# A change to a kernel

A Trainium2 kernel in Tile. Each change is traced through the code before it is run; then its result is given, and at the end why.

## The inputs

The reference program's inputs, by name, type and shape:

~~~text
x: float32 [64, 32, 512]
itok_B_0_15: int32 [64]
itok_B_6_15: int32 [64]
itok_Bx16_0_63: int32 [64, 16]
itok_B_207_1644: int32 [64]
L0_cond_weights: float32 [16, 32, 32]
L1_cond_base_weight: float32 [512, 512]
L1_cond_base_bias: float32 [512]
L1_cond_lora_A_w: float32 [32, 16, 512]
L1_cond_lora_B_w: float32 [32, 512, 16]
L2_cond_Wq: float32 [4096, 512]
L2_cond_Wk: float32 [1024, 512]
L2_cond_Wv: float32 [1024, 512]
L2_cond_Wo: float32 [512, 4096]
L2_cond_q_norm_w: float32 [128]
L2_cond_k_norm_w: float32 [128]
L2_cond_k_cache: float32 [64, 32, 8, 128]
L2_cond_v_cache: float32 [64, 32, 8, 128]
L3_cond_weights: float32 [16, 32, 32]
~~~

## The kernel

This version passes the check below. Parts that the changes do not touch are left out, as marked.

~~~python
import math
from contextlib import ExitStack
import numpy as np
import concourse.bass as bass
import concourse.tile as tile
from concourse import mybir
from concourse._compat import with_exitstack
from concourse.masks import make_identity
F32 = mybir.dt.float32
I32 = mybir.dt.int32
AF = mybir.ActivationFunctionType
ALU = mybir.AluOpType
AX = mybir.AxisListType
PSUM = bass.MemoryType.PSUM
# ... lines 15 to 23 left out
P = 128
B, S, HID = 64, 32, 512
NT = B * S // P
NB = P // S
NC = HID // P
D = 128
HK, REP = 8, 4
NPAIR = HK // 2
NG = 2
KG = HK // NG
L = 512
LA = L + S
PAGES, PSIZE = 64, 32
NPP = L // PSIZE
# ... lines 38 to 71 left out
):
    nc = tc.nc
    def across(ap, n):
        return bass.AP(tensor=ap.tensor, offset=ap.offset, ap=[[0, P], [1, n]])
# ... lines 76 to 84 left out
    wpool = ctx.enter_context(tc.tile_pool(name="weights", bufs=1))
# ... lines 86 to 90 left out
    same = const.tile([P, P], F32, name="same")
# ... lines 92 to 116 left out
    table = ints_sb[:, I_TABLE : I_TABLE + B * NC]
# ... lines 118 to 132 left out
    w_sb = {}
    def load_kv_weights(g, kind, i, queue=nc.sync):
        if i == 0:
            w_sb[kind] = wpool.tile(
                [P, NC, KG * D], F32, name=f"w{'kv'[kind]}{g}", tag=f"w{kind}"
            )
        queue.dma_start(
            out=w_sb[kind][:, :, i * 2 * D : (i + 1) * 2 * D],
            in_=wkv[2 * g + i][:, :, kind * 2 * D : (kind + 1) * 2 * D],
        )
    def load_q_weights(g, k, i, queue=nc.sync):
        if i == 0:
            w_sb["q", k] = wpool.tile([P, NC, REP * D], F32, name=f"wq{g}_{k}", tag=f"w{2 + k}")
        part = slice(i * NC // 2, (i + 1) * NC // 2)
        queue.dma_start(out=w_sb["q", k][:, part], in_=wq[KG * g + k][:, part])
    def load_o_weights(k, i, queue=nc.sync):
        if i == 0:
            tag = f"w{(1, 0, 2, 3, 4, 5, 6, 7)[k]}"
            w_sb["o", k] = wpool.tile([P, REP, HID], F32, name=f"wo{k}", tag=tag)
        part = slice(i * REP // 2, (i + 1) * REP // 2)
        queue.dma_start(out=w_sb["o", k][:, part], in_=wo[k][:, part])
    x_dram = [dram.tile([P, HID], F32, name=f"x_{t}") for t in range(NT)]
    xT_dram = [dram.tile([P, NC, P], F32, name=f"xT_{t}") for t in range(NT)]
    xS_dram = [dram.tile([P, 2, NC, P], F32, name=f"xS_{p}") for p in range(NT // 2)]
    rot_dram = [dram.tile([P, 4, D], F32, name=f"rot_{t}") for t in range(NT)]
    kT_dram = [dram.tile([PAGES, D, KG * PSIZE], F32, name=f"kT_{g}") for g in range(NG)]
    v_dram = [dram.tile([PAGES * PSIZE, KG * D], F32, name=f"v_{g}") for g in range(NG)]
    vn_dram = [
        [dram.tile([P, KG * D], F32, name=f"vn_{g}_{t}") for t in range(NT)] for g in range(NG)
    ]
    o_dram = [
        [dram.tile([P, KG * REP, P], F32, name=f"o_{g}_{t}") for t in range(NT)] for g in range(NG)
    ]
    with ExitStack() as l2:
        proj = ExitStack()
        proj_pool = proj.enter_context(tc.tile_pool(name="proj", bufs=1, side="right"))
        first = ExitStack()
        first_pool = first.enter_context(tc.tile_pool(name="first", bufs=1, side="right"))
        start = ExitStack()
        start_pool = start.enter_context(tc.tile_pool(name="start", bufs=1, side="right"))
        front_pool = l2.enter_context(tc.tile_pool(name="front", bufs=1))
        ps_s = l2.enter_context(tc.tile_pool(name="ps_s", bufs=1, space=PSUM))
        ps_t = l2.enter_context(tc.tile_pool(name="ps_t", bufs=1, space=PSUM))
        ps_m = l2.enter_context(tc.tile_pool(name="ps_m", bufs=1, space=PSUM))
        ps_a = first.enter_context(tc.tile_pool(name="ps_a", bufs=1, space=PSUM))
        room = {}
# ... lines 179 to 181 left out
        steps = [(g, t) for g in range(NG) for t in range(NT)]
        units = [(s, j) for s in range(len(steps)) for j in range(NB)]
        lo, hi = slice(0, NC // 2), slice(NC // 2, NC)
        class Turn:
            def __init__(self, g, c, pool, bufs):
                self.g, self.c, self.pool, self.bufs = g, c, pool, bufs
                self.first = 2 * g * PAGES * PSIZE + c * P
                self.rows = pool.tile([P, 2, 2 * D], F32, name="page_rows", bufs=bufs[0])
                nc.sync.dma_start(out=self.rows, in_=self.cached(0))
            def cached(self, what):
                return bass.AP(
                    tensor=kv_cache.tensor,
                    offset=kv_cache.offset + self.first * 4 * D + what * 2 * D,
                    ap=[[4 * D, P], [PAGES * PSIZE * 4 * D, 2], [1, 2 * D]],
                )
            def turn(self):
                if self.g:
                    self.ps = room["o"].tile([P, HID], F32, name="pageT_ps", tag="o3")
                else:
                    self.ps = ps_s.tile([P, 2 * HID], F32, name="s_ps")
                for k in range(KG):
                    nc.tensor.transpose(
                        self.ps[:, k * P : (k + 1) * P],
# ... lines 205 to 207 left out
            def keep(self):
                self.turned = self.pool.tile(
                    [P, 4, KG, PSIZE], F32, name="page_T", bufs=self.bufs[1]
                )
                nc.scalar.copy(
                    self.turned, self.ps[:, :HID].rearrange("d (k p s) -> d p k s", k=KG, p=4)
                )
            def store(self):
# ... lines 216 to 225 left out
        def angles():
            raw_of = {}
            for name, src in (("q", q_norm), ("k", k_norm)):
                raw_of[name] = start_pool.tile([P, 2, D // 2], F32, name=f"{name}_raw")
                nc.sync.dma_start(
                    out=raw_of[name].rearrange("p a b -> p (a b)"), in_=across(src, D)
                )
            freq = start_pool.tile([P, D // 2], F32, name="freq")
            nc.sync.dma_start(out=freq, in_=across(inv_freq, D // 2))
# ... lines 235 to 240 left out
            trig = w_sb["trig"] = wpool.tile([P, 2, NT, D // 2], F32, name="trig", tag="w8")
            first_two = wpool.tile([P, 2, NT, D // 2], F32, name="angles", tag="w6")
            last_two = wpool.tile([P, 2, n], F32, name="rests", tag="w7")
# ... lines 244 to 264 left out
            nc.vector.tensor_scalar(turns, turns, ROUND, None, ALU.subtract)
# ... lines 266 to 279 left out
            for name, scale in (("q", -SCALE * ROOT), ("k", ROOT)):
                raw = raw_of[name]
                for what in ("cos", "sin"):
                    norm_w[name, what] = start_pool.tile(
                        [P, 2, D // 2], F32, name=f"{name}_{what}"
# ... lines 285 to 289 left out
        def rotary(t):
            rot = start_pool.tile([P, 4, D], F32, name="rot", bufs=2)
            for i, (name, what) in enumerate(
                (("q", "cos"), ("q", "sin"), ("k", "cos"), ("k", "sin"))
            ):
                nc.vector.tensor_tensor(
                    rot[:, i, :].rearrange("p (a b) -> p a b", a=2),
                    w_sb["trig"][:, ("cos", "sin").index(what), t, :]
                    .unsqueeze(1)
                    .to_broadcast([P, 2, D // 2]),
                    norm_w[name, what],
# ... lines 301 to 303 left out
        def store_rotary(t):
            nc.sync.dma_start(out=rot_dram[t], in_=rot_of.pop(t))
        class First:
            def __init__(self, t):
                self.t = t
                self.x = first_pool.tile([P, HID], F32, name="x_sb", bufs=5)
                nc.sync.dma_start(out=self.x, in_=x[t * P : (t + 1) * P, :])
            def fetch(self):
                self.rows = first_pool.tile([P, S], F32, name="mix_rows", bufs=2)
                gather(self.rows, w0, cond_rows[:, self.t : self.t + 1])
                if self.t % 2 == 0:
                    at = slice(self.t // 2, self.t // 2 + 1)
                    lora["a"] = first_pool.tile([P, HID], F32, name="a_rows")
                    gather(lora["a"], lora_a, lora["rows"][:, at])
                    lora["b"] = first_pool.tile([P, HID], F32, name="b_rows", bufs=2)
                    gather(lora["b"], lora_b, lora["rows"][:, at])
                self.b_rows = lora["b"]
            def diagonal(self):
                self.diag = first_pool.tile([P, NB, S], F32, name="mix_diag", bufs=2)
# ... lines 323 to 328 left out
            def mix(self):
                self.ps = ps_a.tile([P, HID], F32, name="mix_ps", tag="mix")
                nc.tensor.matmul(
                    self.ps,
# ... lines 333 to 337 left out
            def add(self):
                nc.vector.tensor_tensor(self.x, self.ps, self.x, ALU.add)
            def bias(self):
                nc.gpsimd.tensor_tensor(self.x, self.x, lora["bias"], ALU.add)
            def turn(self, src, name, tag):
                self.ps_of_turn = ps_a.tile([P, NC, P], F32, name=f"{name}_ps", tag=tag)
                for c in range(NC):
# ... lines 345 to 347 left out
            def turn_a(self):
                self.turn(lora["a"], "aT", "to")
            def keep_a(self):
                lora["aT"] = first_pool.tile([P, NC, P], F32, name="aT")
                nc.scalar.copy(lora["aT"], self.ps_of_turn)
            def turn_x(self):
                self.turn(self.x, "x1T", "tx")
            def keep_x(self):
                self.xT = first_pool.tile([P, NC, P], F32, name="x1T", bufs=2)
                nc.scalar.copy(self.xT, self.ps_of_turn)
            def ranks(self):
                self.h = ps_a.tile([P, P], F32, name="h_ps", tag="tx")
                for c in range(NC):
                    nc.tensor.matmul(
                        self.h,
                        lhsT=lora["aT"][:, c, :],
                        rhs=self.xT[:, c, :],
                        start=(c == 0),
                        stop=(c == NC - 1),
                    )
            def own_ranks(self):
                self.hT = first_pool.tile([P, P], F32, name="hT", bufs=2)
                nc.vector.tensor_tensor(self.hT, self.h, lora["mask"][self.t % 2], ALU.mult)
            def linear(self, chunks):
                if chunks[0] == 0:
                    self.ps = ps_a.tile([P, HID], F32, name="l1_ps", tag="l")
                for c in chunks:
                    nc.tensor.matmul(
                        self.ps,
                        lhsT=self.xT[:, c, :] if c < NC else self.hT,
                        rhs=lora["base"][:, c, :] if c < NC else self.b_rows,
                        start=(c == 0),
                        stop=(c == NC),
# ... lines 381 to 383 left out
            def keep_out(self):
                p, i = divmod(self.t, 2)
                pool = first_pool if p else proj_pool
                name = "ab"[i]
                self.x2T = pool.tile([P, NC, P], F32, name=f"x_{name}")
                nc.scalar.copy(self.x2T, self.ps_of_turn)
                if p == 0:
                    pair_of[0].x[name] = self.x2T
            def sums(self):
                p = self.t // 2
                pool = first_pool if p else proj_pool
                a, b = first_of[self.t - 1].x2T, self.x2T
                s = pool.tile([P, NC, P], F32, name="x_12")
                nc.vector.tensor_tensor(s[:, lo], b[:, lo], b[:, hi], ALU.add)
                nc.vector.tensor_tensor(s[:, hi], s[:, lo], a[:, lo], ALU.subtract)
                r = pool.tile([P, NC, P], F32, name="x_34")
                nc.vector.tensor_tensor(r[:, lo], a[:, lo], b[:, lo], ALU.subtract)
                nc.vector.tensor_tensor(r[:, hi], a[:, hi], s[:, hi], ALU.subtract)
# ... lines 402 to 406 left out
            def store(self):
# ... lines 408 to 411 left out
        lora = {}
        last_scores = []
        def own_ranks(i):
            mask_i = first_pool.tile([P, P], I32, name=f"mask_i{i}")
            nc.gpsimd.iota(
                mask_i, pattern=[[-RANK, NB], [0, S]], base=-i * P // 2, channel_multiplier=1
            )
            low = small.tile([P, P], F32, name="mask_low", bufs=1)
            mask = first_pool.tile([P, P], F32, name=f"lora_mask{i}")
# ... lines 421 to 424 left out
        class Step:
            def __init__(self, s):
                self.g, self.t = steps[s]
                self.qT = {}
        class Pair:
            def __init__(self, i):
# ... lines 431 to 435 left out
                self.steps = []
                for j in (0, 1):
                    s = step_of[2 * i + j] = Step(2 * i + j)
                    self.steps.append(s)
            def load(self, name):
# ... lines 441 to 446 left out
                self.x[name] = proj_pool.tile([P, NC, P], F32, name=f"x_{name}")
                nc.sync.dma_start(out=self.x[name], in_=src)
            def load_rotary(self):
                for i, step in enumerate(self.steps):
                    step.rot = proj_pool.tile([P, 4, D], F32, name=f"rot_{i}")
                    nc.sync.dma_start(out=step.rot, in_=rot_dram[step.t])
        class Plain:
            def __init__(self, pair, i, kind):
                self.pair, self.i, self.kind = pair_of[pair], i, kind
                self.step = self.pair.steps[i]
            def project(self, c):
                if c == 0:
                    self.ps = ps_m.tile([P, HID], F32, name="proj_ps", tag="m")
                nc.tensor.matmul(
                    self.ps,
                    lhsT=self.pair.x["ab"[self.i]][:, c, :],
                    rhs=w_sb[self.kind][:, c, :],
                    start=(c == 0),
                    stop=(c == NC - 1),
                )
            def take_values(self):
                self.v = proj_pool.tile([P, KG * D], F32, name="v_rows")
                nc.scalar.copy(self.v, self.ps)
            def store_values(self):
                nc.sync.dma_start(out=vn_dram[self.step.g][self.step.t], in_=self.v)
            def take_keys(self, norm):
                norm.raw = proj_pool.tile([P, REP, D], F32, name="raw", bufs=6)
                nc.scalar.copy(norm.raw, self.ps.rearrange("p (h d) -> p h d", h=REP))
        def block_sum(b, what):
            if (what, b) == (3, 0):
                for i, tag in ((2, 7), (1, 6), (4, 8)):
                    w_sb["sum", i] = None
            if what != 3 and w_sb["sum", what] is None:
                w_sb["sum", what] = wpool.tile(
                    [P, 2, NC // 2, REP * D], F32, name=f"sum{what}", tag=f"w{ {1: 6, 2: 7, 4: 8}[what]}"
                )
            w = blocks(b)
            a, op, b = {
                3: ("22", ALU.subtract, "3"),
                2: ("3", ALU.add, "11"),
                1: ("22", ALU.subtract, "2"),
                4: ("21", ALU.subtract, "2"),
            }[what]
            nc.vector.tensor_tensor(w[str(what)], w[a], w[b], op)
        def blocks(b):
            even, odd = w_sb["q", 2 * b], w_sb["q", 2 * b + 1]
            found = {"11": even[:, lo], "21": even[:, hi], "3": odd[:, lo], "22": odd[:, hi]}
            for i in (1, 2, 4):
                if w_sb["sum", i] is not None:
                    found[str(i)] = w_sb["sum", i][:, b]
            return found
        class Block:
            ORDER = (
                ("a", lo, "11"),
                ("a", hi, "21"),
                ("12", hi, "2"),
                ("12", lo, "1"),
                ("34", hi, "22"),
                ("34", lo, "3"),
                ("b", hi, "4"),
            )
            def __init__(self, pair, b):
                self.pair, self.b = pair_of[pair], b
            def project(self, i, c):
                x, half, w = self.ORDER[i]
                if c == 0:
                    self.ps = ps_m.tile([P, HID], F32, name="proj_ps", tag="m")
                nc.tensor.matmul(
                    self.ps,
                    lhsT=self.pair.x[x][:, half][:, c, :],
# ... lines 517 to 522 left out
            def add(self, dst, src):
                nc.vector.tensor_tensor(
                    dst, self.ps.rearrange("p (h d) -> p h d", h=REP), src, ALU.add
                )
            def take(self, i, norm):
                if i == 0:
                    self.u = self.new()
                    nc.scalar.copy(self.u, self.ps.rearrange("p (h d) -> p h d", h=REP))
                elif i == 1:
                    norm.raw = self.new()
                    self.add(norm.raw, self.u)
                elif i == 2:
                    self.add(self.u, self.u)
                elif i == 3:
                    self.v = self.new()
                    self.add(self.v, self.u)
                elif i == 4:
                    norm.raw = self.new()
                    self.add(norm.raw, self.v)
                elif i == 5:
# ... lines 543 to 548 left out
        class Norm:
            def __init__(self, pair, i, k=None):
                self.i, self.step, self.k = i, pair_of[pair].steps[i], k
# ... lines 552 to 558 left out
            def power(self):
# ... lines 560 to 568 left out
            def straight(self):
                which = 2 if self.k is None else 0
# ... lines 571 to 577 left out
            def swapped(self):
                which = 3 if self.k is None else 1
                self.b = proj_pool.tile([P, REP, D], F32, name="rot_b", tag="sq", bufs=2)
                half = D // 2
                for i in (0, 1):
                    nc.vector.tensor_tensor(
                        self.b[:, :, i * half : (i + 1) * half],
                        self.raw[:, :, (1 - i) * half : (2 - i) * half],
                        self.step.rot[:, which, i * half : (i + 1) * half]
                        .unsqueeze(1)
                        .to_broadcast([P, REP, half]),
# ... lines 589 to 592 left out
            def turn(self):
                if "o" in room:
                    self.tp = room["o"].tile([P, REP, P], F32, name="head_ps", tag="o3")
# ... lines 596 to 599 left out
            def keep(self):
                if self.k is None:
                    dst = front_pool.tile([P, NB, KG, S], F32, name="kT_new", bufs=3)
                    self.step.kT_new = dst
                else:
                    dst = front_pool.tile(
                        [P, NB, REP, S], F32, name=f"qT_{self.i}", bufs=(4, 6)[self.i]
                    )
                    self.step.qT[self.k] = dst
                nc.scalar.copy(
                    dst.rearrange("p j h s -> p h j s"),
                    self.tp.rearrange("p h (j s) -> p h j s", j=NB),
                )
        class Unit:
            def __init__(self, u):
                self.u = u
                self.s, self.j = units[u]
# ... lines 617 to 624 stand in the diff
                        ints_sb[i * S : i * S + 1, at : at + NC],
                        engines=[SP],
                        min_val=0,
                        max_val=PAGES - 1,
                        skip_runtime_bounds_check_because="a page table holds pages of the cache",
                    )
                    for c in range(NC):
                        nc.sync.dma_start(
                            out=self.kT[:, c * (NPP // NC) + i].rearrange("p k s -> p (k s)"),
                            in_=kT_dram[g][bass.ds(page[c], 1)].rearrange("a d f -> (a d) f"),
                        )
                self.b, self.v = b, []
            def fetch_values(self):
                at = slice(self.b * NC + len(self.v), self.b * NC + len(self.v) + 1)
                v = room["v"].tile([P, KG * D], F32, name="v_sb", bufs=8)
                gather(v, v_dram[self.g][:, :], v_rows[:, at])
                self.v.append(v)
            def mask(self):
                self.pen = room["attn"].tile([P, LA], F32, name="pen")
# ... lines 644 to 646 left out
            def fetch_new(self):
                self.v_new = room["v"].tile([P, D], F32, name="v_new", bufs=3)
# ... lines 649 to 654 left out
            def begin(self):
                nc.scalar.copy(
                    self.kT[:, NPP].rearrange("p k s -> p (k s)"),
                    step_of[self.s].kT_new[:, self.j].rearrange("p k s -> p (k s)"),
                )
                self.new = room["attn"].tile([P, KG, S], F32, name="p_new")
                self.sm, self.total, self.pT, self.o_ps = {}, {}, {}, {}
            def scores(self, k):
                q = step_of[self.s].qT[k][:, self.j].rearrange("p h s -> p (h s)")
                ps = ps_s.tile([P, 2 * HID], F32, name="s_ps")
                last_scores[:] = [ps]
                first, n1 = HID - CUT, CUT // PSIZE
                nc.tensor.matmul(
                    ps[:, first:HID], lhsT=q, rhs=self.kT[:, :n1, k, :], start=True, stop=True
                )
                nc.tensor.matmul(
                    ps[:, HID : first + LA], lhsT=q, rhs=self.kT[:, n1:, k, :], start=True, stop=True
                )
                sm = self.sm[k] = room["attn"].tile([P, LA], F32, name="sm", bufs=3)
                top = small.tile([P, 1], F32, name="top")
                nc.vector.tensor_tensor_reduce(
                    out=sm,
                    in0=ps[:, first : first + LA],
# ... lines 678 to 685 left out
                nc.scalar.activation(sm, sm, AF.Exp, bias=top, scale=-1.0, accum_out=total)
# ... lines 687 to 692 left out
            def flip_new(self):
                if last_scores:
                    ps = last_scores.pop()[:, :P]
                else:
                    ps = ps_s.tile([P, 2 * HID], F32, name="s_ps")[:, :P]
                nc.tensor.transpose(ps, self.new.rearrange("p k s -> p (k s)"), ident)
                self.pT_new = room["attn"].tile([P, P], F32, name="pT_new")
                nc.scalar.copy(self.pT_new, ps)
            def flip(self, k):
                ps = ps_t.tile([P, NC, P], F32, name="pT_ps", tag="t")
                for c in range(NC):
                    nc.tensor.transpose(ps[:, c, :], self.sm[k][:, c * P : (c + 1) * P], ident)
                pT = self.pT[k] = room["attn"].tile([P, NC, P], F32, name="pT")
                nc.vector.tensor_copy(pT, ps)
            def values(self, k):
                if k == 0:
                    self.o_three = room["o"].tile([P, KG - 1, HID], F32, name="o_ps", tag="o")
                    self.o_ps = {i: self.o_three[:, i, :P] for i in range(KG - 1)}
                elif k == KG - 1:
                    self.o_ps[k] = room["o"].tile([P, HID], F32, name="o_ps3", tag="o3")[:, :P]
                for c in range(NC):
# ... lines 714 to 720 left out
            def values_new(self):
                for k in range(KG):
                    rows_k = slice(k * S, (k + 1) * S)
                    nc.tensor.matmul(
                        self.o_ps[k],
                        lhsT=self.v_new[rows_k, :],
                        rhs=self.pT_new[rows_k, :],
                        start=False,
                        stop=True,
                    )
            def finish(self):
                if self.j == 0:
                    oT_of[self.s] = room["attn"].tile([P, KG * REP, P], F32, name="oT", bufs=1)
                dst = oT_of[self.s].rearrange("p (k h) s -> p k h s", k=KG)[
                    :, :, :, self.j * S : (self.j + 1) * S
                ]
                nc.scalar.copy(
                    dst[:, KG - 1], self.o_ps[KG - 1].rearrange("p (h s) -> p h s", h=REP)
                )
                nc.scalar.copy(
                    dst[:, : KG - 1],
# ... lines 742 to 748 stand in the diff
        def run(slot, where):
            for do, args in plan.pop((slot, where), ()):
                do(*args)
        step_of, pair_of, unit_of, turn_of, first_of = {}, {}, {}, {}, {}
        oT_of, rot_of = {}, {}
        pieces = []
        busy = {}
        turning = set()
        def norm_piece(slot):
            if not pieces or pieces[0][0] > slot or busy.get(slot, 0) >= 2:
                return
            busy[slot] = busy.get(slot, 0) + 1
            _, piece, norm = pieces.pop(0)
            piece()
            if norm:
                slot += 1
                while slot in turning or (slot - VLAG) % KG == KG - 1:
# ... lines 766 to 769 left out
        def begin_norm(slot, norm):
            at(slot, "act", norm.squares)
            at(slot + 1, "power", norm.power)
            for piece in (norm.scale, norm.straight, norm.swapped, norm.sum):
                pieces.append((slot + 2, piece, norm if piece == norm.sum else None))
        def begin_plain(pair, i, kind, slots):
            part = Plain(pair, i, kind)
            for c, slot in enumerate(slots):
                at(slot, "pe", part.project, c)
            last = slots[-1]
            if kind:
                at(last, "act", part.take_values)
                at(last, "store", part.store_values)
            else:
                norm = Norm(pair, i)
                at(last, "act", part.take_keys, norm)
                at(last, "pe", begin_norm, last, norm)
        def begin_block(pair, b, slots):
            block = Block(pair, b)
            for i in range(7):
                for c in (0, 1):
                    at(slots[2 * i + c], "pe", block.project, i, c)
                last = slots[2 * i + 1]
                norm = None
                if i in (1, 4, 5, 6):
                    norm = Norm(pair, i // 5, 2 * b + (i in (4, 5)))
                    at(last, "pe", begin_norm, last, norm)
                at(last, "act" if i == 0 else "dve", block.take, i, norm)
                busy[last] = busy.get(last, 0) + (0, 1, 1, 1, 1, 2, 1)[i]
        def call(table, key, name, *args):
            getattr(table[key], name)(*args)
        def make(table, key, what, *args, **kw):
            table[key] = what(*args, **kw)
        WINDOW = 2 * SLOTS
        AHEAD = 1
        n_pairs = len(steps) // 2
        for i in range(n_pairs):
            home = WINDOW * (i - 1) - AHEAD
            g, p = divmod(i, NT // 2)
            if i == 0:
                at(home - 10, "fetch", make, pair_of, 0, Pair, 0)
            for w, name in ((23, "a"), (27, "12"), (30, "34"), (31, "b")):
                if i + 1 < n_pairs:
                    if name == "a":
                        at(home + w, "store", make, pair_of, i + 1, Pair, i + 1)
                    at(home + w, "store", call, pair_of, i + 1, "load", name)
            at(home + 6, "fetch", call, pair_of, i, "load_rotary")
            w = home
            for kind, j, slots in (
                (1, 0, (0, 0, 1, 2)),
                (1, 1, (3, 3, 4, 5)),
                (0, 0, (6, 6, 7, 8)),
                (0, 1, (9, 9, 10, 10)),
            ):
                slots = [home + w for w in slots]
                at(slots[0], "fetch", begin_plain, i, j, kind, slots)
            for b, slots in enumerate(
                (
                    (11, 11, 12, 13, 14, 14, 15, 16, 17, 17, 18, 19, 20, 20),
                    (21, 22, 23, 23, 24, 25, 26, 26, 27, 28, 29, 29, 30, 31),
                )
            ):
# ... lines 832 to 839 stand in the diff
                    loads = [(load_o_weights, k) for k in range(2 * KG)]
# ... lines 841 to 849 stand in the diff
        n = KG * len(units)
        begin = -WINDOW - AHEAD - 10
        ready = -6
# ... lines 853 to 863 stand in the diff
            at(home, "turn", call, *f, "turn_x")
# ... lines 865 to 874 stand in the diff
            at(home + 5, "store", call, *f, "store")
            if t % 2:
                at(home + 5, "dve", call, *f, "sums")
                at(home + 6, "store", call, *f, "store_sums")
            home = SLOTS * t + 9
            turning.add(home)
            at(home - 6, "fetch", lambda t: make(turn_of, t, Turn, 1, t, room["pages"], (1, 1)), t)
            at(home, "turn", call, turn_of, t, "turn")
            at(home, "keep", call, turn_of, t, "keep")
            at(home + 1, "store", call, turn_of, t, "store")
# ... lines 885 to 900 stand in the diff
            at(KG * u - 1, "fetch", call, unit_of, u, "fetch_new")
# ... lines 902 to 949 stand in the diff
            new, k = None, i % KG
            if 0 <= i < n:
                new = unit_of[i // KG]
                new.scores(k)
            if LAG <= i < n + LAG:
                turned = unit_of[(i - LAG) // KG]
                turned.flip((i - LAG) % KG)
            run(i, "pe")
            run(i, "power")
            norm_piece(i)
            if LAG <= i < n + LAG and (i - LAG) % KG == KG - 1:
                turned.flip_new()
            run(i, "turn")
            if i >= VLAG:
                old = unit_of[(i - VLAG) // KG]
                old.values((i - VLAG) % KG)
                if (i - VLAG) % KG == KG - 1:
                    old.values_new()
                    at(i, "act", old.finish)
                    if old.j == NB - 1:
                        at(i + 1, "store", old.store)
            if new:
                new.divide(k)
            run(i, "dve")
            norm_piece(i)
            norm_piece(i)
            run(i, "keep")
            run(i, "act")
            run(i, "store")
        with tc.manual_schedule(engines=ENGINES):
            adapt_sb = first_pool.tile([P, NT // 2], I32, name="adapt_sb")
            for i in (0, 1):
                nc.sync.dma_start(
                    out=adapt_sb[i * P // 2 : (i + 1) * P // 2, :],
                    in_=bass.AP(
                        tensor=ints.tensor,
                        offset=ints.offset + I_ADAPT + i,
                        ap=[[2 * N_INT, P // 2], [2, NT // 2]],
# ... lines 988 to 1012 stand in the diff
                    nc.gpsimd.iota(key_i, pattern=[[1, LA]], base=0, channel_multiplier=0)
                    nc.vector.tensor_copy(key_f, key_i)
                    nc.vector.memset(key_f[:, L:], -BIG)
                    v_rows = rows_of(const, "v_rows", table, B * NC, PSIZE, lane32_f)
            assert next(more, "end") == "end"
            for i in range(begin + 11, n + VLAG):
                if i == ready - 1:
                    start.close()
                    room["kT"] = l2.enter_context(tc.tile_pool(name="kT", bufs=2))
                if i == -2:
                    first.close()
                    pages = ExitStack()
                    room["pages"] = pages.enter_context(
                        tc.tile_pool(name="pages", bufs=1, side="right")
                    )
                    room["v"] = l2.enter_context(tc.tile_pool(name="v", bufs=2))
                    room["attn"] = l2.enter_context(tc.tile_pool(name="attn", bufs=2))
                    room["o"] = l2.enter_context(tc.tile_pool(name="ps_o", bufs=1, space=PSUM))
                if i == SLOTS * NT + 8:
                    pages.close()
                if i == n - 27:
                    assert not pieces
                    proj.close()
                    o_pools.append(
                        ctx.enter_context(tc.tile_pool(name="o_first", bufs=1, side="right"))
                    )
                slot(i)
            run(n + VLAG, "store")
        assert not plan and not pieces, plan
    with ExitStack() as l3:
        sums = l3.enter_context(tc.tile_pool(name="sums", bufs=1))
        pool = l3.enter_context(tc.tile_pool(name="out", bufs=1))
        psum = l3.enter_context(tc.tile_pool(name="out_ps", bufs=2, space=PSUM))
        HALF = HID // 2
        def block(g, half):
            cols = slice(half * HALF, (half + 1) * HALF)
            return [w_sb["o", KG * g + k][:, :, cols] for k in range(KG)]
        def new_block(name):
            w = sums.tile([P, KG, REP, HALF], F32, name=name)
            return [w[:, k] for k in range(KG)]
        def combine(dst, a, b, op):
            for d, p, q in zip(dst, a, b):
                nc.vector.tensor_tensor(d, p, q, op)
        def product(o, w):
            ps = psum.tile([P, HID], F32, name="out_ps", tag="p", bufs=6)
            for i in range(KG * REP):
                nc.tensor.matmul(
                    ps[:, :HALF],
                    lhsT=o[:, i, :],
                    rhs=w[i // REP][:, i % REP, :],
                    start=(i == 0),
                    stop=(i == KG * REP - 1),
                )
            return ps[:, :HALF]
        def add(dst, a, b):
            nc.vector.tensor_tensor(dst, a, b, ALU.add)
        w11, w_3, w21, w22 = block(0, 0), block(0, 1), block(1, 0), block(1, 1)
        lo, hi = slice(0, HALF), slice(HALF, HID)
        def mixed(t, x3, diag):
            ps = psum.tile([P, HID], F32, name="mix_ps")
            nc.tensor.matmul(
                ps, lhsT=diag.rearrange("p j c -> p (j c)"), rhs=x3, start=True, stop=True
            )
            y = pool.tile([P, HID], F32, name="y", bufs=2)
            add(y, ps, x3)
            nc.sync.dma_start(out=out[t * P : (t + 1) * P, :], in_=y)
        with tc.manual_schedule(engines=ENGINES):
            waiting = []
            for pair in range(NT // 2):
                t = 2 * pair
                names = ("a11", "a12", "a21", "a22")
                if pair:
                    a11, a12, a21, a22 = [
                        (pool if pair % 2 and name < "a2" else o_pools[0]).tile(
                            [P, KG * REP, P], F32, name="o_in", tag=name
                        )
                        for name in names
                    ]
                    for i, o in enumerate((a11, a12, a21, a22)):
# ... lines 1092 to 1124 stand in the diff
                add(x3[1][:, hi], x3[1][:, hi], p17)
                p_3 = product(a12, w22)
                add(x3[0][:, hi], p_3, x3[0][:, hi])
                p_6 = product(a11, w_2)
                for part in (x3[1][:, lo], x3[1][:, hi], x3[0][:, hi]):
                    add(part, p_6, part)
                p_5 = product(a21, w_1)
                add(x3[1][:, hi], p_5, x3[1][:, hi])
                add(x3[0][:, hi], p_5, x3[0][:, hi])
                diag = [channel_diagonal(pool, w3, t + i) for i in (0, 1)]
                p_4 = product(a22, w_4)
                add(x3[1][:, lo], p_4, x3[1][:, lo])
                waiting = [(t + i, x3[i], diag[i]) for i in (0, 1)]
            for at_last in waiting:
                mixed(*at_last)
def kernel(
    x,
# ... lines 1142 to 1159 left out
):
# ... lines 1161 to 1164 left out
    pages = np.asarray(itok_Bx16_0_63).reshape(B * NC, P // PSIZE)
    ints = np.concatenate(
        [
# ... lines 1168 to 1171 left out
            np.repeat(pages.T, PSIZE, axis=0),
# ... lines 1173 to 1175 left out
    def contraction_first(w, n, width):
        return np.asarray(w).reshape(n, width, NC, P).transpose(0, 3, 2, 1)
    def by_pair(cache):
        return np.asarray(cache).reshape(PAGES * PSIZE, NPAIR, 2 * D).transpose(1, 0, 2)
    arrays = {
# ... lines 1181 to 1184 left out
        "base_w": contraction_first(L1_cond_base_weight, 1, HID)[0],
        "base_b": np.asarray(L1_cond_base_bias),
# ... lines 1187 to 1199 left out
        / np.power(np.float32(THETA), np.arange(0, D, 2, dtype=np.float32) / np.float32(D)),
# ... lines 1201 to 1207 left out
    args.append(nc.dram_tensor("out", (B * S, HID), F32, kind="ExternalOutput").ap())
# ... lines 1209 to 1212 left out
~~~

## The check

Each version is built for the chip and then run in the instruction-level simulator with its race detector on. The run must end, and the outputs must be finite and agree with the reference within bounds. A version can fail by a data race, a semaphore race, a deadlock, NaN or inf, wrong values, a read of memory that it has not written, or a refusal by the build. The simulator fills memory that was never written with NaN and refuses most reads of bytes that still belong to an earlier tile. Tile gives a tile its slot at its first write; tiles of one tag take their slots in the order in which the code first writes them, while other ready work may be reordered; a deadlock over slots is found when the kernel is built.

## Change 1, to the kernel above

~~~diff
--- before.py
+++ after.py
@@ -617,8 +617,7 @@
                 g, t = steps[self.s]
                 self.g, self.t = g, t
                 b = t * NB + self.j
-                pool, tag = (wpool, "w8") if self.u in spare else (room["kT"], "kT")
-                self.kT = pool.tile([P, NPP + 1, KG, PSIZE], F32, name="kT", tag=tag)
+                self.kT = room["kT"].tile([P, NPP + 1, KG, PSIZE], F32, name="kT")
                 at = I_TABLE + b * NC
                 for i in range(NPP // NC):
                     _, page = nc.values_load_multi_w_load_instructions(
@@ -742,7 +741,8 @@
                     self.o_three[:, :, :P].rearrange("p k (h s) -> p k h s", h=REP),
                 )
             def store(self):
-                nc.sync.dma_start(out=o_dram[self.g][self.t], in_=oT_of.pop(self.s))
+                queue = nc.sync if self.s < len(steps) - 3 else nc.gpsimd
+                queue.dma_start(out=o_dram[self.g][self.t], in_=oT_of.pop(self.s))
         plan = {}
         def at(slot, where, do, *args):
             plan.setdefault((slot, where), []).append((do, args))
@@ -832,8 +832,8 @@
                 slots = [home + w for w in slots]
                 at(slots[0], "fetch", begin_block, i, b, slots)
             if p == 0:
-                sums = [(b, what) for b in (0, 1) for what in (3, 2, 1, 4)]
-                for w, one in zip((5, 6, 7, 9, 10, 11, 12, 13), sums):
+                sums = [(b, what) for b in (0, 1) for what in (3, 2, 1)] + [(0, 4), (1, 4)]
+                for w, one in zip((5, 6, 7, 9, 10, 11, 17, 18), sums):
                     at(home + w, "dve", block_sum, *one)
             if p == NT // 2 - 1:
                 if g == NG - 1:
@@ -841,9 +841,7 @@
                 else:
                     loads = [(load_kv_weights, g + 1, k) for k in (1, 0)]
                     loads += [(load_q_weights, g + 1, k) for k in range(KG)]
-                places = [6, 11, 21, 23, 32, 34, 36, 38]
-                if g == NG - 1:
-                    places[-1] += 4
+                places = [6, 11, 21, 23, 32, 34] + ([27, 25] if g == NG - 1 else [36, 38])
                 for w, load in zip(places, loads):
                     for j in (0, 1):
                         at(home + w + j, "store", *load, j, nc.gpsimd)
@@ -853,11 +851,11 @@
         for t in range(NT):
             home = -WINDOW - AHEAD - 6 + 2 * t
             f = [first_of, t]
-            at(home - 5 if t > 4 else begin + t // 2, "fetch", make, *f, First, t)
+            at(home - 5 if t > 1 else begin, "fetch", make, *f, First, t)
             at(max(begin, home - 4), "pool", call, *f, "fetch")
             at(home - 2, "dve", call, *f, "diagonal")
             at(home - 1, "pe", call, *f, "mix")
-            at(home - 1, "dve", call, *f, "add")
+            at(home - 1, "power", call, *f, "add")
             if t % 2 == 0:
                 at(home - 1, "turn", call, *f, "turn_a")
                 at(home - 1, "keep", call, *f, "keep_a")
@@ -865,10 +863,10 @@
             at(home, "keep", call, *f, "keep_x")
             at(home + 1, "pool", call, *f, "bias")
             at(home + 1, "pe", call, *f, "ranks")
-            at(home + 1, "dve", call, *f, "own_ranks")
+            at(home + 1, "power", call, *f, "own_ranks")
             at(home + 2, "pe", call, *f, "linear", (0, 1, 2))
             at(home + 3, "pe", call, *f, "linear", (3, 4))
-            at(home + 3, "dve", call, *f, "add")
+            at(home + 3, "power", call, *f, "add")
             at(home + 4, "store", call, *f, "store_x")
             at(home + 4, "turn", call, *f, "turn_out")
             at(home + 4, "keep", call, *f, "keep_out")
@@ -885,16 +883,14 @@
         for c in range(NT):
             home = -27 + c
             key = -1 - c
-            at(home - 3 if c > 3 else begin + 2, "fetch", make, turn_of, key, Turn, 0, c, start_pool, (4, 2))
+            at(home - 3 if c > 3 else begin + 8, "fetch", make, turn_of, key, Turn, 0, c, start_pool, (4, 2))
             at(home, "turn", call, turn_of, key, "turn")
             at(home, "keep", call, turn_of, key, "keep")
             at(home + 1, "store", call, turn_of, key, "store")
-            at(begin + 11 + c // 2, "dve", rotary, c)
-            at(begin + 11 + c // 2, "store", store_rotary, c)
-        spare = range(len(units) - 6, len(units), 3)
+            at(begin + 11 + c, "dve", rotary, c)
+            at(begin + 11 + c, "store", store_rotary, c)
         for u in range(len(units)):
-            early_by = u >= spare[0]
-            at(KG * (u - 1 - early_by) if u else ready, "fetch", make, unit_of, u, Unit, u)
+            at(KG * (u - 1) if u else ready, "fetch", make, unit_of, u, Unit, u)
             at(KG * (u - 1) + 1 if u else -1, "pool", call, unit_of, u, "mask")
             for c in range(NC):
                 at(KG * u - 1 + c, "pool", call, unit_of, u, "fetch_values")
@@ -902,48 +898,66 @@
             at(KG * u - 2, "act", call, unit_of, u, "begin")
         early = {}
         o_pools = []
-        def fetch_o(name, g, t, i):
+        def early_tile(name):
+            pool, tag = (wpool, "w8") if name == "a11" else (o_pools[0], "a11" if name == "s3" else name)
+            early[name] = pool.tile([P, KG * REP, P], F32, name="o_in", tag=tag)
+        def fetch_o(name, i):
             if i == 0:
-                pool, tag = (o_pools[0], name) if name else (wpool, "w7")
-                early[name] = pool.tile([P, KG * REP, P], F32, name="o_in", tag=tag)
+                early_tile(name)
             part = slice(i * KG * REP // 2, (i + 1) * KG * REP // 2)
+            g, t = int(name[2]) - 1, int(name[1]) - 1
             nc.gpsimd.dma_start(out=early[name][:, part], in_=o_dram[g][t][:, part])
+        def early_sum(dst, a, b, op, i):
+            if dst not in early:
+                early_tile(dst)
+            part = slice(i * KG * REP // 2, (i + 1) * KG * REP // 2)
+            dst, a, b = [early[name][:, part] for name in (dst, a, b)]
+            nc.vector.tensor_tensor(dst, a, b, op)
         def third_weights(k):
             dst = w_sb["o", k][:, :, HID // 2 :]
             nc.vector.tensor_tensor(dst, w_sb["o", KG + k][:, :, HID // 2 :], dst, ALU.subtract)
-        def early_product(key, name, i):
+        def early_product(name, operand, group, half, i):
             if i == 0:
-                early[key] = ps_m.tile([P, HID], F32, name="proj_ps", tag="m")
-            group = KG * (key[0] == "p2")
+                early[name] = ps_m.tile([P, HID], F32, name="proj_ps", tag="m")
+            columns = slice(half * HID // 2, (half + 1) * HID // 2)
             nc.tensor.matmul(
-                early[key][:, : HID // 2],
-                lhsT=early[name][:, i, :],
-                rhs=w_sb["o", group + i // REP][:, i % REP, : HID // 2],
+                early[name][:, : HID // 2],
+                lhsT=early[operand][:, i, :],
+                rhs=w_sb["o", group * KG + i // REP][:, i % REP, columns],
                 start=(i == 0),
                 stop=(i == KG * REP - 1),
             )
-        def early_keep(key):
-            ps = early[key]
-            early[key] = o_pools[0].tile([P, HID // 2], F32, name=f"{key[0]}_{key[1]}")
-            nc.scalar.copy(early[key], ps[:, : HID // 2])
+        def early_keep(name):
+            ps = early[name]
+            early[name] = o_pools[0].tile([P, HID // 2], F32, name=name)
+            nc.scalar.copy(early[name], ps[:, : HID // 2])
         home = n - 33
-        for key, name, g, fetches, begins, over in (
-            (("p1", 1), None, 0, -5, 0, 8),
-            (("p1", 2), "a21", 0, 6, 9, 8),
-            (("p1", 0), "a11", 0, 9, 17, 8),
-            (("p2", 0), "a12", 1, 13, 25, 11),
+        for name, slots in (
+            ("a11", (-1, 0)),
+            ("a21", (6, 7)),
+            ("a12", (8, 9)),
+            ("a22", (11, 12)),
         ):
-            for i in (0, 1):
-                at(home + fetches + i, "store", fetch_o, name, g, 2 * key[1], i)
+            for i, w in enumerate(slots):
+                at(home + w, "store", fetch_o, name, i)
+        for what, begins, over in (
+            (("p1", "a11", 0, 0), 2, 10),
+            (("p2", "a12", 1, 0), 12, 12),
+            (("p7", "s3", 0, 1), 24, 12),
+        ):
             for i in range(KG * REP):
-                at(home + begins + i * over // (KG * REP), "pe", early_product, key, name, i)
-            at(home + begins + over - 1, "act", early_keep, key)
-        for i in (0, 1):
-            at(home + 18 + i, "store", fetch_o, "a22", 1, 1, i)
-            at(home + 20 + i, "store", fetch_o, "a21", 0, 1, i)
-        home = n - 24
+                at(home + begins + i * over // (KG * REP), "pe", early_product, *what, i)
+            at(home + begins + over - 1, "act", early_keep, what[0])
         for k in range(KG):
-            at(home + 19 + k, "dve", third_weights, k)
+            at(home + 12 + k, "dve", third_weights, k)
+        for what, slots in (
+            (("s3", "a11", "a21", ALU.subtract), (17, 19)),
+            (("a21", "a21", "a22", ALU.add), (21, 22)),
+            (("a11", "a21", "a11", ALU.subtract), (24, 26)),
+            (("a12", "a12", "a11", ALU.subtract), (28, 30)),
+        ):
+            for i, w in enumerate(slots):
+                at(home + w, "dve", early_sum, *what, i)
         def slot(i):
             run(i, "fetch")
             run(i, "pool")
@@ -988,25 +1002,24 @@
                     ),
                 )
             lora["rows"] = rows_of(first_pool, "lora_rows", adapt_sb, NT // 2, RANK, lane16_f)
+            lora["base"] = first_pool.tile([P, NC, HID], F32, name="base_sb")
+            lora["bias"] = first_pool.tile([P, HID], F32, name="bias_sb")
             slot(begin)
             more = angles()
             next(more)
-            lora["base"] = first_pool.tile([P, NC, HID], F32, name="base_sb")
-            nc.sync.dma_start(out=lora["base"], in_=base_w)
-            lora["bias"] = first_pool.tile([P, HID], F32, name="bias_sb")
-            nc.sync.dma_start(out=lora["bias"], in_=across(base_b, HID))
+            nc.gpsimd.dma_start(out=lora["base"], in_=base_w)
+            nc.gpsimd.dma_start(out=lora["bias"], in_=across(base_b, HID))
+            for j in (0, 1):
+                at(begin + 6, "store", load_kv_weights, 0, 1, j)
+                at(begin + 8, "store", load_kv_weights, 0, 0, j)
+            for c in range(2 * KG):
+                at(begin + 9 + c, "store", load_q_weights, 0, c // 2, c % 2)
             for i in range(begin + 1, begin + 11):
                 slot(i)
                 if i == begin + 2:
                     lora["mask"] = [own_ranks(0), own_ranks(1)]
                 for _ in range(2 if i > begin + 2 else 0):
                     next(more, None)
-                c = i - begin - 1
-                if c < 2:
-                    for j in (0, 1):
-                        load_kv_weights(0, 1 - c, j)
-                elif c < 10:
-                    load_q_weights(0, (c - 2) // 2, c % 2)
                 if i == begin + 5:
                     nc.vector.tensor_copy(seq_f, ints_sb[:, I_SEQ : I_SEQ + B])
                     key_i = start_pool.tile([P, LA], I32, name="key_i")
@@ -1092,33 +1105,34 @@
                         nc.sync.dma_start(out=o, in_=o_dram[i % 2][t + i // 2])
                 else:
                     a11, a12, a21, a22 = [early[name] for name in names]
-                s3 = wpool.tile([P, KG * REP, P], F32, name="s3", tag="w8")
                 x3 = [pool.tile([P, HID], F32, name="x3", bufs=4) for _ in (0, 1)]
                 for i in (0, 1):
                     nc.sync.dma_start(out=x3[i], in_=x_dram[t + i])
-                p1 = early.get(("p1", pair))
-                if p1 is None:
+                if pair:
                     p_1 = product(a11, w11)
                     p1 = pool.tile([P, HALF], F32, name="p1")
                     nc.scalar.copy(p1, p_1)
-                nc.vector.tensor_tensor(s3, a11, a21, ALU.subtract)
-                add(a21, a21, a22)
-                nc.vector.tensor_tensor(a11, a21, a11, ALU.subtract)
+                    s3 = wpool.tile([P, KG * REP, P], F32, name="s3", tag="w8")
+                    nc.vector.tensor_tensor(s3, a11, a21, ALU.subtract)
+                    add(a21, a21, a22)
+                    nc.vector.tensor_tensor(a11, a21, a11, ALU.subtract)
+                else:
+                    p1 = early["p1"]
                 for at_last in waiting:
                     mixed(*at_last)
                 add(x3[0][:, lo], x3[0][:, lo], p1)
                 add(x3[0][:, hi], x3[0][:, hi], p1)
-                p_2 = early.get(("p2", pair))
-                if p_2 is None:
+                if pair:
                     p_2 = product(a12, w21)
-                nc.vector.tensor_tensor(a12, a12, a11, ALU.subtract)
-                add(x3[0][:, lo], p_2, x3[0][:, lo])
-                p_7 = product(s3, w_3)
-                if pair == 0:
+                    nc.vector.tensor_tensor(a12, a12, a11, ALU.subtract)
+                    p_7 = product(s3, w_3)
+                else:
+                    p_2, p_7 = early["p2"], early["p7"]
                     w_1, w_2, w_4 = new_block("w_1"), new_block("w_2"), new_block("w_4")
                     combine(w_2, w_3, w11, ALU.add)
                     combine(w_1, w22, w_2, ALU.subtract)
                     combine(w_4, w21, w_2, ALU.subtract)
+                add(x3[0][:, lo], p_2, x3[0][:, lo])
                 p17 = pool.tile([P, HALF], F32, name="p17")
                 add(p17, p_7, p1)
                 add(x3[1][:, lo], x3[1][:, lo], p17)
~~~

### Trace

1. The diff, hunk by hunk.
 - `Unit`: `kT` always comes from `room["kT"]` (2 bufs); the `wpool` "w8" spare goes.
 - `Unit.store`: steps 29 to 31 use `nc.gpsimd`.
 - `block_sum` order: both `4` sums move to home+17 and +18 (tag w8).
 - `places`: the last group gets [.., 27, 25] for o weights 6 and 7 (tags w6, w7).
 - `First`: later x loads; `add` and `own_ranks` move from "dve" to "power".
 - Turns 0 to 3 load at begin+8; `rotary` runs one per slot.
 - Early section: a11 in w8, a21/a12/a22/s3 in `o_pools[0]`, products p1, p2, p7 in `ps_m` tag "m", and four sums.
 - Start-up: base and bias go over gpsimd; kv and q loads go through the plan.
 - Tail: pair 0 takes everything from `early`.

2. Numbers. NT = 16, 32 steps, 128 units, n = 512. SLOTS is on a left-out line; KG*NB = 16 per step gives WINDOW = 32. Pair i has home = 32(i-1)-1: -33 for pair 0, 223 for pair 8, 447 for pair 15. begin = -43.

3. Does `kT` with two buffers hold for the last units? Unit u is made at 4(u-1). Unit u-2 makes its last `scores` at 4(u-2)+3 = 4u-5. For u = 127 that is slot 504 against 503. Unit 0 is made at -6 and its pool opens at -7. The reuse is always behind the last read.

4. Is w8 free when sum 4 claims it? `rotary(15)` reads `trig` at begin+26 = -17; `block_sum(0, 4)` is at -33+17 = -16, both on vector, and Tile orders the slot reuse. The first use of "4" is block 0's i = 6 at home+20 = -13, after the sums at -16 and -15. Sum 4 is "21" minus "2"; "2" for b = 0 and 1 is written at home+6 and +10. `(3, 0)` set the dictionary entry to None at home+5, so the tile is made at +17. For pair 8, the old sum 4 was last read at 191+31 = 222 and the new one is first written at 240.

5. Weight loads at the start: kv kind 1 at -37, project from -33; kind 0 at -35, project from -27. q chunks c run at -34+c: q1 at -32 and -31, q0 at -34 and -33, q3 at -28 and -27. Sum (0,3) reads q1 at -28, (0,2) reads q0 at -27, (1,3) reads q3 at -24. Each load stands earlier in the code.

6. O weights in pair 15. Block 1's slots: i = 2 ("2", w7) at +24, +25; i = 3 ("1", w6) at +26, +26; i = 6 ("4", w8) at +30, +31. k = 7 (w7) loads at +25 in "store", behind that slot's "pe"; k = 6 (w6) at +27. The swapped pair 27, 25 could look reversed, but it matches the tags. All eight are issued by 482.

7. `First`. t = 0 has home -39. x for t = 0 and 1 is loaded at -43, t = 2 at -40, used at -36. Five `x_sb` buffers: t's load is at home-5, and t-5's `store_x` and `turn_out` are at home-6. In a slot "pe" runs before "power", so `mix`, `ranks` and `linear (3, 4)` each precede their reader. `lora["mask"]` appears after slot -41 and `own_ranks` needs it at -38. Base is issued after slot(begin) and read at -37, bias at -38. `self.ps` is mix_ps at home-1 and l1_ps at home+3, so `add` takes the right one. The lines behind `gather` and `diagonal` are left out, but they are unchanged.

8. Page turns: `page_rows` has 4 buffers; c = 4 loads at -26 and c = 0 is turned at -27. `rot_dram[0]` and `[1]` are stored at -32 and -31; pair 0 loads them at -27. `start` closes at -7, after all of it.

9. Early tiles: home = 479. a11 loads at 478 "store" into w8, and sum 4's last read is in 478 "pe". a11 is 16*128*4 = 8192 bytes, and so is sum 4. `o_pools[0]` opens before slot 485; a21 is its first tile, at 485 and 486. a12 loads at 487 and 488, a22 at 490 and 491. The name decoding gives a12 = o_dram[1][0] and a21 = o_dram[0][1], as `o_dram[i % 2][t + i // 2]` does for pair 0.

10. Does bank "m" overlap? p1 runs 481 to 490, keep 490 "act". p2 runs 491 to 479+12+11 = 502, keep 502. p7 runs 503 to 514, keep 514. The projections end at 478. Slots must reach 514; VLAG is left out, yet the removed p2 also ended at 479+25+10 = 514 and `assert not plan` held there. Each group has start on i = 0 and stop on i = 15, so no stale has_written bits survive.

11. Operands in time order. `third_weights` at 491 to 494 writes only the upper 256 columns of weights 0 to 3; p1 is over and p2 reads the lower columns of 4 to 7. s3 = a11-a21 at 496, 498; a21 += a22 at 500, 501; a11 = a21-a11 at 503, 505; a12 -= a11 at 507, 509. p2's last read of the old a12 is 502, and p7 starts on s3 at 503 with weights turned into w_3. This is the removed tail's algebra, half by half.

12. Tail. For pair 0, p1, p2 and p7 are SBUF tiles [P, 256], legal in `tensor_tensor`. w_2, w_1 and w_4 are still combined before p_6. For pair > 0, p_2 stays in PSUM while p_7 is made: tag "p" has 6 banks and `mix_ps` has 2, eight in all, the number the Trainium skill's "PSUM — Partial Sum Buffer" page gives. s3 of pair 1 takes w8 after pair 0's `product(a11, w_2)`, earlier in code. Pair 2's a11 takes early s3's slot, last read at 514. `o_first` holds 32 KiB plus three 1 KiB tiles against four before; w8 loses kT's 8704 bytes.

13. Could the gpsimd queue lock up? Its new DMAs at 472, 478 and the last three stores wait only on instructions earlier in the code (PE 472, PE 478, `finish`). No wait points forward. Those stores fill DRAM tiles that the tail reads through sync; they are Tile tiles, so the wait is on completion. DMAs on two queues are otherwise unordered, as "DMA: Bandwidth & Descriptors" says in the Trainium skill.

14. Weighing: no fault was found. The riskiest new access is a11 written into w8 at 478, closed by block 1's last "4" projection in "pe" of that slot; next is the in-place a12 update at 507, closed by p2's end at 502. The remaining doubt lies in unseen lines. The version is expected to pass.

Verdict before the run: it passes the check (chance of passing: 88 in 100).

### Result

The version passed the check. It also gave the right result on a Trainium2 chip.

## Why change 1 passed

A near version deadlocked:

~~~text
DeadlockException: Deadlock detected!
Tile sum4_899 (needed by I-900, InstTensorTensor from kernel.py::490) is waiting for a slot of tag 'w8' of pool 'weights' (bufs=1); all of that tag's slots are held by trig_314.
Tile x_a_966 (needed by I-967, InstTensorCopy from kernel.py::389) is waiting for a slot of tag 'x_a' (without tag= or offset=, a tile's tag is its name) of pool 'first' (bufs=1); all of that tag's slots are held by x_a_766.
If the tiles on a line above must be live at the same time, raise bufs= for their tag or give some of them another tag.
  line 1223, in kernel: with tile.TileContext(nc) as tc:
~~~

From that version to this one:

~~~diff
--- before.py
+++ after.py
@@ -833,6 +833,6 @@
                 at(slots[0], "fetch", begin_block, i, b, slots)
             if p == 0:
-                sums = [(b, what) for b in (0, 1) for what in (3, 2, 1, 4)]
-                for w, one in zip((5, 6, 7, 9, 10, 11, 12, 13), sums):
+                sums = [(b, what) for b in (0, 1) for what in (3, 2, 1)] + [(0, 4), (1, 4)]
+                for w, one in zip((5, 6, 7, 9, 10, 11, 17, 18), sums):
                     at(home + w, "dve", block_sum, *one)
             if p == NT // 2 - 1:
~~~

The easiest place to break is the single slot of tag "w8" (`wpool` has `bufs=1`), which `trig` and then `sum4` use. This change slows the rotary work to `at(begin + 11 + c, "dve", rotary, c)`. With SLOTS taken as 16 (its line is left out), `rotary(15)` reads `trig` at slot -17. The zip `(5, 6, 7, 9, 10, 11, 17, 18)` with `(0, 4)` and `(1, 4)` last puts the first write of `sum4` at -16, behind that read. Block 0 needs "4" only at -13.

The near version kept `(0, 4)` at home + 9 = -24. There `rotary(8)` to `rotary(15)`, at -24 to -17, were still to come behind it on the in-order vector queue, so `trig` could not be released. The message names exactly that pair: sum4_899 waits for 'w8', held by trig_314. Its `x_a` line is likely a consequence. `sums` of First 5 also falls at -24, planned after the block sum, and the next `x_a`, kept at -23, needs its slot.

The old kernel ran two rotary calls per slot and ended at -25, which protected the old zip. The rule that a slot is given at first write and waits for the old tile's readers comes from the checker's rules and the message.

The trace in hindsight. The forecast was right. Step 4 decided it: `rotary(15)` at -17 against the first `sum4` write at -16, with "4" read at -13. Recounting gives the same values. No printed number is false. Step 13's list, "Its new DMAs at 472, 478", is incomplete: weight 6 also moved, to 474 and 475, and follows the last "1" read at 473, so its conclusion stands. The slot numbers rest on SLOTS = 16, inferred in step 2 from a left-out line. Step 10 rests on the left-out VLAG; the result settles that doubt, since `assert not plan` held. It also settles the queue doubt of step 13 and the unseen lines named in step 7, for this build and the chip run reported.

To carry over. When a change spreads out the readers of a tile in a `bufs=1` tag, recount the slot of its last read against the first write of the next tile of that tag, on the same in-order engine queue.
